# A change to a kernel

A Trainium2 kernel in raw Bass. Each change is traced through the code before it is run; then its result is given, and at the end why.

## The inputs

From the reference program:

~~~python
kernel_name = 'mk_seq_postln_d1_jaxref_r8_cc7ee3'
~~~

The reference program's inputs, by name, type and shape:

~~~text
L0_attn_x: float32 [4, 1024, 128]
L0_attn_Wq: float32 [128, 128]
L0_attn_bq: float32 [128]
L0_attn_Wk: float32 [128, 128]
L0_attn_bk: float32 [128]
L0_attn_Wv: float32 [128, 128]
L0_attn_bv: float32 [128]
L0_attn_Wo: float32 [128, 128]
L0_attn_bo: float32 [128]
L0_attn_phase_modulators: float32 [16, 16]
L0_attn_interference_weights: float32 [16]
L0_ffn_router_w: float32 [128, 9]
L0_ffn_router_b: float32 [9]
L0_ffn_w1: float32 [8, 128, 512]
L0_ffn_w2: float32 [8, 512, 128]
~~~

## The kernel

This version passes the check below. Parts that the changes do not touch are left out, as marked.

~~~python
from contextlib import ExitStack
import numpy as np
import concourse.bass as bass
from concourse import mybir
FP32 = mybir.dt.float32
I32 = mybir.dt.int32
ALU = mybir.AluOpType
ACT = mybir.ActivationFunctionType
AX = mybir.AxisListType
TENSOR_ONLY = (mybir.EngineType.PE,)
VECTOR_ONLY = (mybir.EngineType.DVE,)
P = 128
B, S, E = 4, 1024, 128
H, D, W = 16, 8, 16
NE, F, NR = 8, 512, 9
KT = S // P
HALF = 512
NH = B * H
VC = 32
G = 4
QG = S // G
NCH = 2 * W
CK = KT // 2
SLOTS = 4
GT = 4
NG = B * S // (GT * P)
FC = F // P
TAIL = KT // GT
WC = NE * F // 4
PAIRS = NH // 2
FIRST_PAIR = H // 2
SCALE = 1.0 / np.sqrt(D)
KERR = 2.7e-18 * 1000000.0
EPS = 1e-5
SAFE_SCORE = 9000.0
SAFE_PRODUCT = SAFE_SCORE / (SCALE * D)
MAGIC = 1.5 * 2.0 ** 23
TWO_PI = (6.28125, 0.0019352436065673828, 6.357301884918343e-08)
PI = 3.1415925
RSQRT_SEED = float(0x5F3759DF)
LOG2E = float(np.log2(np.e))
EXP2_ALPHA, EXP2_BETA, EXP2_GAMMA = -1.70058876, 14.93555207, 1.54356314
EXP2_BASE, EXP2_REST = 0.5 * 0.50996422, 0.5 * 0.01353417
EXPONENT, MANTISSA, ONE = 0x7F800000, 0x007FFFFF, 0x3F800000
LOWEST = -(2.0 ** 30)
VSTEPS = 7
START = 1
ROWS = 9
GROUPS = 4
ROW_USE = KT
USES = 2 * KT + 1
QK_LOADS = 16 * 2 * GROUPS
def build(nc, x, wq, bq, wk, bk, wv, bv, wo, bo, pm, iw, rw, rb, w1, w2, out):
    q_dram = nc.dram_tensor("q_scratch", (NH, ROWS, S), FP32, kind="Internal").ap()
    k_dram = nc.dram_tensor("k_scratch", (NH, ROWS, S), FP32, kind="Internal").ap()
    v_dram = nc.dram_tensor("v_scratch", (B, P, KT, E), FP32, kind="Internal").ap()
    att_dram = nc.dram_tensor("att_scratch", (B * S // P, P, E), FP32, kind="Internal").ap()
# ... lines 58 to 60 left out
    with ctx:
        def sb(name, shape, dt=FP32):
            return ctx.enter_context(nc.sbuf_tensor(name, shape, dt))
        def ps(name, shape):
            return ctx.enter_context(nc.psum_tensor(name, shape, FP32))
        def sem(name):
            return ctx.enter_context(nc.semaphore(name))
# ... lines 68 to 91 left out
        vpower = sb("vpower", [P, 2, S])
        vprobs = sb("vprobs", [P, 2, S])
        vbits = sb("vbits", [P, S], I32)
        vmant = ring[:, SLOTS - 1, (CK - 1) * S:CK * S]
# ... lines 96 to 105 left out
        tile_x, tile_att, tile_attT, tile_z, tile_x1, tile_x1T, tile_out = (
            sb(n, [P, E]) for n in ("tile_x", "tile_att", "tile_attT", "tile_z", "tile_x1", "tile_x1T", "tile_out"))
# ... lines 108 to 110 left out
        sc = ps("sc", [P, 2, S])
# ... lines 112 to 117 left out
        def apart(engine):
            engine.nop(nofuse=True)
# ... lines 120 to 132 left out
        CONST_DMAS = 12
        def sync_setup(sp):
            def everywhere(ap, n):
                return ap.rearrange("(o n) -> o n", o=1).to_broadcast([P, n])
# ... lines 137 to 185 left out
        def scalar_setup(act):
            act.wait_ge(scale_step, 5)
            nc.scalar.activation(trig[:, :], trig[:, :], ACT.Sin, scale=0.5).then_inc(sine_ready, 1)
            act.wait_ge(consts_loaded, 16 * CONST_DMAS)
            act.preload_act_table(ACT.Exp)
            with act.Fori(0, B) as b:
                act.wait_ge(q_mm, b + 1)
                act.wait_ge(qkv_stored, 48 * b + START)
                act.wait_ge(peak_made, b + START)
                nc.scalar.activation(qt[:, :], sc[:, 1, :], ACT.Identity, bias=bq_sb[:, 0:1]).then_inc(q_made, 1)
                act.wait_ge(k_mm, b + 1)
                nc.scalar.activation(kt_[:, :], sc[:, 0, :], ACT.Identity, bias=bk_sb[:, 0:1]).then_inc(k_made, 1)
# ... lines 198 to 278 left out
        def stepper(dve, signal, base, counted):
            def then(ins):
                ins.then_inc(signal, 1)
                counted[0] += 1
                dve.wait_ge(signal, base + counted[0])
            return then
        def over_tiles(row, nt):
            n = row.shape[1]
            return row[:, :].rearrange("p (o n) -> p o n", o=1).to_broadcast([P, nt, n])
        def wide(a, nt):
            return a.rearrange("p (t o) -> p t o", o=1).to_broadcast([P, nt, NR])
        def norm_views(a, nt):
            cols = [a[:, i * nt:(i + 1) * nt] for i in range(8, 11)]
            return (a[:, 0:6 * nt].rearrange("p (t s) -> p t s", s=6), a[:, 6 * nt:8 * nt].rearrange("p (t s) -> p t s", s=2), *cols)
        def route_views(a, nt):
            return [a[:, i * NR * nt:(i + 1) * NR * nt].rearrange("p (t r) -> p t r", r=NR) for i in range(7)]
        def layer_norm(then, src, dst, nt, views, dve):
            stats, mv, var_, y_, t_ = views
            src, dst = (a.rearrange("p (t e) -> p t e", e=E) for a in (src, dst))
            for t in range(nt):
                last = nc.vector.bn_stats(stats[:, t, :], src[:, t, :])
            then(last)
            apart(dve)
            for t in range(nt):
                last = nc.vector.bn_aggr(mv[:, t, :], stats[:, t, :])
            then(last)
            then(nc.vector.tensor_scalar(var_, mv[:, :, 1], EPS, None, ALU.add))
            then(nc.vector.tensor_scalar(y_.bitcast(I32), var_.bitcast(I32), -0.5, RSQRT_SEED, ALU.mult, ALU.add))
            for _ in range(4):
                then(nc.vector.tensor_tensor(t_, y_, y_, ALU.mult))
                then(nc.vector.scalar_tensor_tensor(t_, t_, -0.5, var_, ALU.mult, ALU.mult))
                then(nc.vector.scalar_tensor_tensor(y_, t_, 1.5, y_, ALU.add, ALU.mult))
            for t in range(nt):
                last = nc.vector.tensor_scalar(dst[:, t, :], src[:, t, :], mv[:, t, 0:1], y_[:, t:t + 1], ALU.subtract, ALU.mult)
            return last
        def route(then, views, four, nt):
            lg, ex, pr, eq, oh, oh2, gates = views
            m4, s4, r4 = four
            def pick(dst, src):
                then(nc.vector.tensor_reduce(m4, src, axis=AX.X, op=ALU.max))
                then(nc.vector.tensor_tensor(eq, src, wide(m4, nt), ALU.is_equal))
                then(nc.vector.tensor_tensor(eq, eq, over_tiles(rank, nt), ALU.mult))
                then(nc.vector.tensor_reduce(m4, eq, axis=AX.X, op=ALU.max))
                then(nc.vector.tensor_tensor(dst, eq, wide(m4, nt), ALU.is_equal))
            then(nc.vector.tensor_reduce(s4, ex, axis=AX.X, op=ALU.add))
            then(nc.vector.reciprocal(r4, s4))
            then(nc.vector.tensor_tensor(pr, ex, wide(r4, nt), ALU.mult))
            pick(oh, pr)
            then(nc.vector.scalar_tensor_tensor(lg, oh, -2.0, pr, ALU.mult, ALU.add))
            pick(oh2, lg)
            then(nc.vector.tensor_tensor(oh, oh, oh2, ALU.add))
            then(nc.vector.tensor_tensor(gates, oh, pr, ALU.mult))
        t_norm = norm_views(tile_small, 1)
        t_route = route_views(tile_small[:, 11:11 + 7 * NR], 1)
# ... lines 333 to 336 left out
        def load_head(sp, m):
            for g in range(GROUPS):
                rows = slice(g * (P // GROUPS), g * (P // GROUPS) + ROWS)
                sp.dma_start(head_q[rows, :], q_dram[bass.ds(m, 1)].rearrange("o r s -> (o r) s")).then_inc(qk_loaded, 16)
                sp.dma_start(head_k[rows, :], k_dram[bass.ds(m, 1)].rearrange("o r s -> (o r) s")).then_inc(qk_loaded, 16)
        def load_batch(sp, b):
            sp.dma_start(qt[:, :], q_dram[bass.ds(b * H, H), 0:D, :]).then_inc(qk_loaded, 16)
            sp.dma_start(kt_[:, :], k_dram[bass.ds(b * H, H), 0:D, :]).then_inc(qk_loaded, 16)
        def load_v(sp, b):
            sp.dma_start(vv[:, :, :], v_dram[bass.ds(b, 1)].rearrange("o p t e -> p (o t) e")).then_inc(v_loaded, 16)
        def store_att(sp, b):
            for qh in range(2):
                sp.dma_start(att_dram[bass.ds(b * KT + 4 * qh, 4)].rearrange("q p e -> p q e"),
                             att[:, :, :].rearrange("p (qb qh) e -> p qh qb e", qh=2)[:, qh]).then_inc(att_stored, 16)
# ... lines 351 to 353 left out
        vexp_step = sem("vexp_step")
# ... lines 355 to 357 left out
        tr_full, tr_read = sem("tr_full"), sem("tr_read")
        norm_step = sem("norm_step")
        tile_in, tile_weights = sem("tile_in"), [sem("tile_weights_0"), sem("tile_weights_1")]
        tile_attT_ready, tile_attT_made, tile_y = sem("tile_attT_ready"), sem("tile_attT_made"), sem("tile_y")
        tile_x1_made, tile_x1T_ready, tile_x1T_made = sem("tile_x1_made"), sem("tile_x1T_ready"), sem("tile_x1T_made")
        tile_logits, tile_logits_made, tile_exp = sem("tile_logits"), sem("tile_logits_made"), sem("tile_exp")
        tile_hidden, tile_hidden_copied = sem("tile_hidden"), sem("tile_hidden_copied")
        tile_parts = sem("tile_parts")
        tile_gelu, tile_added = sem("tile_gelu"), sem("tile_added")
        tile_step, tile_done, tile_stored, tile_out_free = (
            sem("tile_step"), sem("tile_done"), sem("tile_stored"), sem("tile_out_free"))
        def sync_main(sp):
# ... lines 370 to 380 left out
            def load_weights(sp, cols, k):
                sp.dma_start(tile_w[:, k % 2, :], cols[:, k * WC:(k + 1) * WC]).then_inc(tile_weights[k % 2], 16)
            def tile_loads(i, ahead, values=None):
                sp.wait_ge(tile_x1_made, i + START)
                sp.dma_start(tile_x[:, :], x_tiles[bass.ds(i, 1)].rearrange("o p e -> p (o e)")).then_inc(tile_in, 16)
                sp.dma_start(tile_att[:, :], att_dram[bass.ds(i, 1)].rearrange("o p e -> p (o e)")).then_inc(tile_in, 16)
                sp.wait_ge(tile_parts, 4 * i + START)
                load_weights(sp, w1_cols, 0)
                load_weights(sp, w1_cols, 1)
# ... lines 390 to 402 left out
                for k in range(2):
                    sp.wait_ge(tile_parts, 4 * i + k + 1 + START)
                    load_weights(sp, w2_cols, k + 2)
            for b in range(1, B):
# ... lines 407 to 415 left out
        def put_values(pool, n, values, buf):
            nc.gpsimd.tensor_copy(vh[:, buf, :, 0:D], values).then_inc(vh_copied, 1)
            pool.wait_ge(vh_copied, n + 1)
            apart(pool)
            for j, factor in enumerate((EXP2_BASE, EXP2_REST)):
                last = nc.gpsimd.tensor_scalar(vlast[:, buf, j, 0:D], vh[:, buf, KT - 1, 0:D], factor, None, ALU.mult)
            last.then_inc(vh_ready, 1)
        def copy_values(pool, n, buf):
            pool.wait_ge(v_loaded, 16 * (n // H + 1))
            pool.wait_ge(slot_free, NCH * (n - 1) + SLOTS)
            put_values(pool, n, vv[:, :, bass.ds((n % H) * D, D)], buf)
        def pool_main(pool):
# ... lines 428 to 434 left out
            copy_values(pool, H, 0)
            def store_tile(i, last=False):
                copy_values(pool, 2 * (i + FIRST_PAIR) + 1, 1)
                if not last:
                    copy_values(pool, 2 * (i + FIRST_PAIR) + 2, 0)
                pool.wait_ge(tile_done, i + 1)
                pool.dma_start(out_tiles[bass.ds(i, 1)].rearrange("o p e -> p (o e)"), tile_out[:, :]).then_inc(tile_stored, 16)
                pool.wait_ge(tile_stored, 16 * (i + 1))
                pool.sem_inc(tile_out_free, 1)
# ... lines 444 to 446 left out
        def scalar_main(act):
            act.preload_act_table(ACT.Exp)
            scale_bits = scales[0:1, :].bitcast(I32)
            scale = [act.alloc_register(f"scale_{w2}") for w2 in range(2)]
            def quads(n, first, last):
                with act.Fori(first, last) as quad:
                    for i in range(8):
                        pair, half, w2 = i // 4, (i // 2) % 2, i % 2
                        w, chunk = 4 * quad + 2 * pair + w2, NCH * n + 8 * quad + i
                        if i in (0, 2):
                            act.wait_ge(sc_free, USES * n + ROW_USE + 1 + CK * (half + 1))
                        if half == 0:
                            act.reg_load(scale[w2], scale_bits[:, bass.ds(w * H + n % H, 1)])
                        act.wait_ge(slot_free, chunk + 1)
                        apart(act)
                        cols = CK * S - (S if half == 1 and w2 == 1 else 0)
                        nc.scalar.activation(ring[:, i % SLOTS, 0:cols],
                                             scores[:, bass.ds(n % 2, 1), half * CK:(half + 1) * CK, :].rearrange("p o k s -> p (o k s)")[:, 0:cols],
                                             ACT.Exp, scale=scale[w2]).then_inc(probs_ready, 1)
            with act.Fori(0, H) as n:
                quads(n, 0, 4)
            with act.Fori(0, PAIRS - FIRST_PAIR) as i:
                n = 2 * (i + FIRST_PAIR)
                quads(n, 0, 3)
                act.wait_ge(tile_logits_made, i + 1)
                nc.scalar.activation(t_ex, t_lg, ACT.Exp).then_inc(tile_exp, 1)
                quads(n, 3, 4)
                quads(n + 1, 0, 1)
                act.wait_ge(tile_hidden_copied, 4 * (i + 1))
                nc.scalar.activation(tile_h[:, :], tile_h[:, :], ACT.Gelu).then_inc(tile_gelu, 1)
                act.preload_act_table(ACT.Exp)
                quads(n + 1, 1, 4)
        def slot_of(use):
            return sc[:, use % 2, :]
        def max_tile(pe, m, t, slot_read=None):
            if t == 0:
                pe.wait_ge(qk_loaded, QK_LOADS * (m + 1))
# ... lines 484 to 495 left out
        def broadcast_rowmax(pe, m):
            pe.wait_ge(sc_free, USES * m + KT)
            for t in range(KT):
                last = nc.tensor.matmul(slot_of(ROW_USE)[:, t * P:(t + 1) * P], rowmax[:, t:t + 1].to_broadcast([P, P]),
                                        ident[:, :], start=True, stop=True)
            last.then_inc(sc_full, 1)
        def shifted_tile(pe, m, k):
            use = ROW_USE + 1 + k
            pe.wait_ge(sc_free, USES * m + max(use - 1, ROW_USE + 1))
            for half in range(2):
                first = (2 * (k % 2) + half) * (P // GROUPS)
                cols = slice(half * HALF, (half + 1) * HALF)
                last = nc.tensor.matmul(slot_of(use)[:, cols], head_k[first:first + ROWS, k * P:(k + 1) * P],
                                        head_q[first:first + ROWS, cols], start=True, stop=True)
            last.then_inc(sc_full, 1)
        def weigh_values(pe, n, buf, pair, half):
            if pair == 0 and half == 0:
                pe.wait_ge(vh_ready, n + 1)
            pe.wait_ge(probs_ready, NCH * n + 4 * pair + 2 * half + 2 + START)
            for k in range(CK):
                for g in range(G):
                    qh, w2 = g // 2, g % 2
                    col = k * S + qh * HALF
                    sums = pv[g * VC:(g + 1) * VC, pair % 2, :]
                    if half == 1 and k == CK - 1 and w2 == 1:
                        continue
                    last = nc.tensor.matmul(sums, vh[:, buf, half * CK + k, :], ring[:, 2 * half + w2, col:col + HALF],
                                            start=(half == 0 and k == 0), stop=(half == 1 and k == CK - 1))
            if half == 1:
                for j, (stream, step) in enumerate(((vpower, 2), (vprobs, VSTEPS))):
                    pe.wait_ge(vexp_step, VSTEPS * (8 * n + pair) + step)
                    for qh in range(2):
                        g = 2 * qh + 1
                        last = nc.tensor.matmul(pv[g * VC:(g + 1) * VC, pair % 2, :], vlast[:, buf, j, :],
                                                stream[:, pair % 2, qh * HALF:(qh + 1) * HALF], start=False, stop=(j == 1))
            last.then_inc(slot_free, 2)
        def transpose_numer(pe, n, quad):
            pe.wait_ge(tr_read, 4 * n + quad + START)
            for pair in range(2):
                pe.wait_ge(pv_read, 8 * n + 2 * quad + pair + 1)
                for blk in range(4):
                    last = nc.tensor.transpose(tr[:, pair, blk * P:(blk + 1) * P],
                                               numer[:, pair, blk * P:(blk + 1) * P], ident[:, :])
            last.then_inc(tr_full, 1)
        def tile_attention(pe, i, n):
            pe.wait_ge(tile_in, 32 * (i + 1))
            pe.wait_ge(tr_read, 4 * n + 1 + START)
            nc.tensor.transpose(tr[:, 0, 0:P], tile_att[:, :], ident[:, :]).then_inc(tile_attT_ready, 1)
        def tile_projection(pe, i):
            pe.wait_ge(tile_attT_made, i + 1)
            nc.tensor.matmul(tr[:, 1, 0:E], tile_attT[:, :], wo_sb[:, :], start=True, stop=True).then_inc(tile_y, 1)
        def tile_transpose(pe, i):
            pe.wait_ge(tile_x1_made, i + 1 + START)
            nc.tensor.transpose(tr[:, 0, 0:P], tile_x1[:, :], ident[:, :]).then_inc(tile_x1T_ready, 1)
        def tile_router(pe, i):
            pe.wait_ge(tile_x1T_made, i + 1)
            nc.tensor.matmul(tr[:, 1, 0:NR], tile_x1T[:, :], rw_sb[:, :], start=True, stop=True).then_inc(tile_logits, 1)
        def tile_slice(pe, i, m, k):
            pe.wait_ge(tile_weights[k % 2], 64 * i + 16 * (k // 2 + 1))
            if k == 0:
                pe.wait_ge(sc_free, USES * (m + 1))
            elif k >= 2:
                pe.wait_ge(tile_hidden_copied, 4 * i + k - 1)
            for j in range(2 * FC):
                last = nc.tensor.matmul(sc[:, k % 2, j * P:(j + 1) * P], tile_w[:, k % 2, j * P:(j + 1) * P], tile_x1T[:, :], start=True, stop=True)
            last.then_inc(tile_hidden, 1)
        def tile_part_two(pe, i, m, wi):
            pe.wait_ge(tile_weights[wi % 2], 64 * i + 32 + 16 * (wi // 2 + 1))
            if wi == 0:
                pe.wait_ge(tile_gelu, i + 1)
                pe.wait_ge(sc_free, USES * (m + 1))
            for e in (2 * wi, 2 * wi + 1):
                for c in range(FC):
                    col = (e * FC + c) * P
                    last = nc.tensor.matmul(sc[:, 1, e * P:(e + 1) * P], tile_h[:, col:col + P], tile_w[:, wi % 2, col - wi * WC:col - wi * WC + P],
                                            start=(c == 0), stop=(c == FC - 1))
            last.then_inc(tile_parts, 1)
        def head_products(pe, n, tile_no=None, part=0, more=True):
            buf = 1 if part == 2 else 0
            for quad in range(4):
                for wi in range(4):
                    if quad == 2 and wi == 0 and part == 1 and tile_no is not None:
                        tile_router(pe, tile_no)
                    if wi == 0 and quad:
                        pe.wait_ge(pv_read, 8 * n + 2 * quad - 1)
                    weigh_values(pe, n, buf, 2 * quad + wi // 2, wi % 2)
                    if wi == 0 and quad:
                        if quad == 2 and part == 1 and tile_no is not None:
                            pe.wait_ge(tile_logits_made, tile_no + 1)
                        transpose_numer(pe, n, quad - 1)
                    at = 4 * quad + wi
                    if more:
                        if at == 0 and tile_no is not None:
                            max_tile(pe, n + 1, 0, (tile_hidden_copied, 4 * tile_no + 3) if part == 2 else None)
                            max_tile(pe, n + 1, 1, (tile_hidden_copied, 4 * tile_no + 4) if part == 2 else (tile_added, tile_no + START))
# ... lines 591 to 593 left out
                        elif at == 4:
                            broadcast_rowmax(pe, n + 1)
                        elif 6 <= at < 10:
                            shifted_tile(pe, n + 1, 2 * (at - 6))
                            shifted_tile(pe, n + 1, 2 * (at - 6) + 1)
                    if tile_no is not None and part == 1:
                        if quad == 1 and wi:
                            if wi == 1:
                                tile_attention(pe, tile_no, n)
                            elif wi == 2:
                                tile_projection(pe, tile_no)
                            else:
                                tile_transpose(pe, tile_no)
                        elif 11 <= at < 15:
                            tile_slice(pe, tile_no, n + 1, at - 11)
                    if tile_no is not None and part == 2 and 11 <= at < 15:
                        tile_part_two(pe, tile_no, n + 1 if more else n, at - 11)
            transpose_numer(pe, n, 3)
        def tensor_main(pe):
            for t in range(KT):
                max_tile(pe, 0, t)
            broadcast_rowmax(pe, 0)
            for k in range(KT):
                shifted_tile(pe, 0, k)
            with nc.Fori(0, FIRST_PAIR, engines=TENSOR_ONLY, hint_back_edge=True) as i:
                head_products(pe, 2 * i, part=1)
                head_products(pe, 2 * i + 1, part=2)
            with nc.Fori(0, PAIRS - FIRST_PAIR - 1, engines=TENSOR_ONLY, hint_back_edge=True) as i:
                n = 2 * (i + FIRST_PAIR)
                head_products(pe, n, i, 1)
                head_products(pe, n + 1, i, 2)
            head_products(pe, NH - 2, PAIRS - FIRST_PAIR - 1, 1)
            head_products(pe, NH - 1, PAIRS - FIRST_PAIR - 1, 2, more=False)
        def reduce_max(dve, m, t):
            dve.wait_ge(sc_full, USES * m + t + 1)
            nc.vector.tensor_reduce(rowmax[:, t:t + 1], sc[:, t % 2, :], axis=AX.X, op=ALU.max).then_inc(sc_free, 1)
        def set_row(dve, m):
            dve.wait_ge(sc_full, USES * m + ROW_USE + 1)
            nc.vector.scalar_tensor_tensor(head_q[:, :], sc[:, ROW_USE % 2, :], row_sign[:, 0:1], head_q[:, :],
                                           ALU.mult, ALU.add).then_inc(sc_free, 1)
        def copy_scores(dve, m, k):
            use = ROW_USE + 1 + k
            dve.wait_ge(sc_full, USES * m + use + 1)
            nc.vector.tensor_copy(scores[:, bass.ds(m % 2, 1), k, :].rearrange("p o s -> p (o s)"), sc[:, use % 2, :]).then_inc(sc_free, 1)
        def exponentials(dve, m, pair, first=False):
            base = VSTEPS * (8 * m + pair)
            score = scores[:, bass.ds(m % 2, 1), KT - 1, :].rearrange("p o s -> p (o s)")
            bits, mant, power, probs = vbits[:, :], vmant, vpower[:, pair % 2, :], vprobs[:, pair % 2, :]
            then = stepper(dve, vexp_step, base, [0])
            dve.wait_ge(sc_free, USES * (m + 1))
            if not first:
                dve.wait_ge(vexp_step, base)
            apart(dve)
            then(nc.vector.tensor_scalar(bits, score, scales_log2[:, bass.ds((2 * pair + 1) * H + m % H, 1)], LOWEST, ALU.mult, ALU.max))
            then(nc.vector.tensor_scalar(power.bitcast(I32), bits, EXPONENT, 0x40000000, ALU.bitwise_and, ALU.bitwise_xor))
            then(nc.vector.tensor_scalar(mant.bitcast(I32), bits, MANTISSA, ONE, ALU.bitwise_and, ALU.bitwise_or))
            then(nc.vector.tensor_scalar(bits, bits, EXPONENT | MANTISSA, 0x40000000, ALU.bitwise_and, ALU.bitwise_xor))
            then(nc.vector.scalar_tensor_tensor(probs, mant, EXP2_ALPHA, mant, ALU.add, ALU.mult))
            then(nc.vector.scalar_tensor_tensor(probs, probs, EXP2_BETA, bits.bitcast(FP32), ALU.add, ALU.mult))
            nc.vector.scalar_tensor_tensor(probs, mant, EXP2_GAMMA, probs, ALU.add, ALU.mult).then_inc(vexp_step, 1)
        def copy_numer(dve, n, quad, pair):
            dve.wait_ge(slot_free, SLOTS + NCH * n + 8 * quad + 4 * (pair + 1))
            dve.wait_ge(tr_full, 4 * n + quad + START)
            nc.vector.tensor_copy(numer[:, pair, :], pv[:, pair, :]).then_inc(pv_read, 1)
        def normalise(dve, n, quad):
            dve.wait_ge(tr_full, 4 * n + quad + 1 + START)
            blocks = tr[:, :, :].rearrange("p a (m c) -> p (a m) c", c=VC)
            nc.vector.reciprocal(recip[:, :], blocks[:, :, D]).then_inc(norm_step, 1)
            dve.wait_ge(norm_step, 8 * n + 2 * quad + 1)
            nc.vector.tensor_tensor(coef[:, :], recip[:, :],
                                    wl_wide[:, 2 * quad:2 * quad + 2, :, :].rearrange("p a t w -> p (a t w)"),
                                    ALU.mult).then_inc(norm_step, 1)
            dve.wait_ge(norm_step, 8 * n + 2 * quad + 2)
            nc.vector.tensor_tensor(parts[:, 2 * quad:2 * quad + 2, :, :, :].rearrange("p a t w d -> p (a t w) d"), blocks[:, :, 0:D],
                                    coef[:, :].rearrange("p (g o) -> p g o", o=1).to_broadcast([P, 32, D]),
                                    ALU.mult).then_inc(tr_read, 1)
        def sum_wavelengths(dve, n):
            dve.wait_ge(tr_read, 4 * (n + 1) + START)
            dve.wait_ge(att_stored, 32 * (n // H) + START)
            nc.vector.tensor_reduce(att[:, :, bass.ds((n % H) * D, D)], parts[:, :, :, :, :].rearrange("p a t w d -> p t d a w"),
                                    axis=AX.XY, op=ALU.add).then_inc(att_made, 1)
        def tile_part_one_vector(dve, i, step, then):
            if step == 0:
                dve.wait_ge(tile_in, 32 * (i + 1))
                dve.wait_ge(tile_attT_ready, i + 1)
                nc.vector.tensor_copy(tile_attT[:, :], tr[:, 0, 0:P]).then_inc(tile_attT_made, 1)
                then(nc.vector.tensor_tensor(tile_z[:, :], tile_x[:, :], bo_sb[:, :], ALU.add))
            elif step == 1:
                dve.wait_ge(tile_y, i + 1)
                then(nc.vector.tensor_tensor(tile_z[:, :], tile_z[:, :], tr[:, 1, 0:E], ALU.add))
                layer_norm(then, tile_z[:, :], tile_x1[:, :], 1, t_norm, dve).then_inc(tile_x1_made, 1)
            elif step == 2:
                dve.wait_ge(tile_x1T_ready, i + 1)
                nc.vector.tensor_copy(tile_x1T[:, :], tr[:, 0, 0:P]).then_inc(tile_x1T_made, 1)
            elif step == 3:
                dve.wait_ge(tile_logits, i + 1)
                then(nc.vector.tensor_tensor(t_lg, tr[:, 1, 0:NR].rearrange("p (t r) -> p t r", r=NR), over_tiles(rb_sb, 1), ALU.add))
                then(nc.vector.tensor_reduce(t_four[0], t_lg, axis=AX.X, op=ALU.max))
                nc.vector.tensor_tensor(t_lg, t_lg, wide(t_four[0], 1), ALU.subtract).then_inc(tile_logits_made, 1)
        def copy_hidden(dve, i, k):
            dve.wait_ge(tile_hidden, 4 * i + k + 1)
            if k == 0:
                dve.wait_ge(tile_parts, 4 * i + START)
            nc.vector.tensor_copy(tile_h[:, k * S:(k + 1) * S], sc[:, k % 2, :]).then_inc(tile_hidden_copied, 1)
        def tile_gates(dve, i, then):
            dve.wait_ge(tile_exp, i + 1)
            route(then, t_route, t_four, 1)
            then(nc.vector.scalar_tensor_tensor(tile_z[:, :], tile_x1[:, :], t_route[6][:, 0, NE:NE + 1], tile_x1[:, :], ALU.mult, ALU.add))
        def tile_finish(dve, i, then):
            dve.wait_ge(tile_parts, 4 * (i + 1) + START)
            for e in range(NE - 1):
                then(nc.vector.scalar_tensor_tensor(tile_z[:, :], sc[:, 1, e * P:(e + 1) * P], t_route[6][:, 0, e:e + 1],
                                                    tile_z[:, :], ALU.mult, ALU.add))
            e = NE - 1
            nc.vector.scalar_tensor_tensor(tile_z[:, :], sc[:, 1, e * P:(e + 1) * P], t_route[6][:, 0, e:e + 1],
                                           tile_z[:, :], ALU.mult, ALU.add).then_inc(tile_added, 1)
            dve.wait_ge(tile_added, i + 1 + START)
            dve.wait_ge(tile_out_free, i + START)
            layer_norm(then, tile_z[:, :], tile_out[:, :], 1, t_norm, dve).then_inc(tile_done, 1)
        def vector_head(dve, n, i=None, part=0, then=None, more=True):
            for quad in range(4):
                for wi in range(4):
                    at = 4 * quad + wi
                    if at == 8 and part == 1:
                        tile_part_one_vector(dve, i, 3, then)
                    if wi == 0 and quad:
                        normalise(dve, n, quad - 1)
                    if wi % 2 == 1:
                        copy_numer(dve, n, quad, wi // 2)
                    if more:
                        if at < 4:
                            reduce_max(dve, n + 1, 2 * at)
                            reduce_max(dve, n + 1, 2 * at + 1)
                        elif at == 5:
                            set_row(dve, n + 1)
                        elif 6 <= at < 10:
                            if at == 6:
                                dve.wait_ge(probs_ready, NCH * n + START)
                            copy_scores(dve, n + 1, 2 * (at - 6))
                            copy_scores(dve, n + 1, 2 * (at - 6) + 1)
                    if quad == 1 and wi and part == 1:
                        tile_part_one_vector(dve, i, wi - 1, then)
                    if 11 <= at < 15 and part == 1:
                        copy_hidden(dve, i, at - 11)
                    if at == 14 and part == 2:
                        tile_finish(dve, i, then)
                    if at == 6 and part == 2:
                        tile_gates(dve, i, then)
                    if at % 2 == 1 and at < 15:
                        exponentials(dve, n, at // 2 + 1)
                    elif at == 15 and more:
                        exponentials(dve, n + 1, 0)
            normalise(dve, n, 3)
            sum_wavelengths(dve, n)
        def vector_main(dve):
            for t in range(KT):
                reduce_max(dve, 0, t)
            set_row(dve, 0)
            for k in range(KT):
                copy_scores(dve, 0, k)
            exponentials(dve, 0, 0, first=True)
            with nc.Fori(0, H, engines=VECTOR_ONLY, hint_back_edge=True) as n:
                vector_head(dve, n)
            def pair(i, last):
                n = 2 * (i + FIRST_PAIR)
                counted = [0]
                then = stepper(dve, tile_step, TILE_STEPS * i, counted)
                vector_head(dve, n, i, 1, then)
                vector_head(dve, n + 1, i, 2, then, more=not last)
                assert counted[0] == TILE_STEPS, counted
            with nc.Fori(0, PAIRS - FIRST_PAIR - 1, engines=VECTOR_ONLY, hint_back_edge=True) as i:
                pair(i, False)
            pair(PAIRS - FIRST_PAIR - 1, True)
        TILE_STEPS = 60
        gen_masked, gen_scores, gen_read = sem("gen_masked"), sem("gen_scores"), sem("gen_read")
        gen_step = sem("gen_step")
        gen_sine, gen_exp = sem("gen_sine"), sem("gen_exp")
        gen_angle, gen_shifted = sem("gen_angle"), sem("gen_shifted")
        gen_weighed = sem("gen_weighed")
        gen_tr, gen_tr_read, gen_pv = sem("gen_tr"), sem("gen_tr_read"), sem("gen_pv")
        g_raw, g_s, g_x, g_n, g_t, g_c = (scores[:, 0, i, :] for i in range(6))
# ... lines 775 to 779 left out
        GEN_STEPS = 11
        def sync_general(sp):
            with sp.Fori(0, B) as b:
                sp.wait_ge(att_made, H * KT * b + START)
                load_batch(sp, b)
                load_v(sp, b)
                sp.wait_ge(att_made, H * KT * (b + 1) + START)
                store_att(sp, b)
# ... lines 788 to 805 left out
        def scalar_general(act):
            with act.Fori(0, NH * KT) as j:
                with act.Fori(0, W) as w:
                    act.wait_ge(gen_angle, j * W + w + 1)
                    nc.scalar.activation(g_c, g_t, ACT.Sin, scale=0.5).then_inc(gen_sine, 1)
                    act.wait_ge(gen_shifted, j * W + w + 1)
                    nc.scalar.activation(g_p, g_t, ACT.Exp, bias=g_neg, accum_out=g_z).then_inc(gen_exp, 1)
        def vector_general(dve):
            with dve.Fori(0, NH) as n:
                with dve.Fori(0, KT) as t:
# ... lines 816 to 825 left out
                    with dve.Fori(0, W) as w:
                        dve.wait_ge(gen_read, j + 1)
                        i = j * W + w
                        done = i * GEN_STEPS
                        nc.vector.tensor_scalar(g_s, g_raw, scales[:, bass.ds(w * H + n % H, 1)], None, ALU.mult).then_inc(gen_step, 1)
                        dve.wait_ge(gen_step, done + 1)
                        nc.vector.scalar_tensor_tensor(g_x, g_s, KERR, g_s, ALU.mult, ALU.mult).then_inc(gen_step, 1)
                        dve.wait_ge(gen_step, done + 2)
                        nc.vector.tensor_scalar(g_n, g_x, 1.0 / (2.0 * np.pi), MAGIC, ALU.mult, ALU.add).then_inc(gen_step, 1)
                        dve.wait_ge(gen_step, done + 3)
                        nc.vector.tensor_scalar(g_n, g_n, MAGIC, None, ALU.subtract).then_inc(gen_step, 1)
                        src = g_x
                        for part_no, part in enumerate(TWO_PI):
                            dve.wait_ge(gen_step, done + 4 + part_no)
                            nc.vector.scalar_tensor_tensor(g_t, g_n, -part, src, ALU.mult, ALU.add).then_inc(gen_step, 1)
                            src = g_t
                        dve.wait_ge(gen_step, done + 7)
# ... lines 843 to 845 left out
                        dve.wait_ge(gen_step, done + 8)
                        nc.vector.tensor_scalar(g_x, g_x, -2.0, 1.0, ALU.mult, ALU.add).then_inc(gen_step, 1)
                        dve.wait_ge(gen_step, done + 9)
                        nc.vector.tensor_tensor(g_t, g_s, g_x, ALU.mult).then_inc(gen_step, 1)
                        dve.wait_ge(gen_step, done + 10)
                        nc.vector.tensor_reduce(g_neg, g_t, axis=AX.X, op=ALU.max, negate=True).then_inc(gen_shifted, 1)
                        dve.wait_ge(gen_exp, i + 1)
                        nc.vector.reciprocal(g_max, g_z).then_inc(gen_step, 1)
                        dve.wait_ge(gen_step, done + 11)
                        nc.vector.tensor_tensor(g_coef, g_max, wl_weight[:, bass.ds(w, 1)], ALU.mult).then_inc(gen_weighed, 1)
                        dve.wait_ge(gen_weighed, 2 * i + 1)
                        nc.vector.scalar_tensor_tensor(g_acc, g_p, g_coef, g_acc, ALU.mult, ALU.add).then_inc(gen_weighed, 1)
                        dve.wait_ge(gen_weighed, 2 * i + 2)
                        apart(dve)
                    dve.wait_ge(gen_tr, j + 1 + START)
                    nc.vector.tensor_copy(g_pT, sc[:, 1, :]).then_inc(gen_tr_read, 1)
                    dve.wait_ge(gen_pv, j + 1)
                    dve.wait_ge(att_stored, 32 * (n // H) + START)
# ... lines 864 to 869 left out
        def area(i, n=1):
            return pool_area[:, i * HALF:(i + n) * HALF]
# ... lines 872 to 887 left out
        def sync_ff(sp, groups):
            first = NG - groups
            def load(g):
                sp.dma_start(tiles(xg), x_tiles[bass.ds((g + first) * GT, GT)].rearrange("t p e -> p t e")).then_inc(ff_in, 16)
                sp.dma_start(tiles(ag), att_dram[bass.ds((g + first) * GT, GT)].rearrange("t p e -> p t e")).then_inc(ff_in, 16)
            def store(g):
                sp.dma_start(out_tiles[bass.ds((g + first) * GT, GT)].rearrange("t p e -> p t e"), tiles(yo)).then_inc(ff_stored, 16)
            sp.wait_ge(att_stored, 32 * B + START)
            load(0)
# ... lines 897 to 906 left out
        def hidden(pe, g, e):
            for c in range(FC):
                i = e * FC + c
                if i < 4:
                    pe.wait_ge(ff_gelu, NE * FC * g + START)
                else:
                    pe.wait_ge(ff_gelu, NE * FC * g + i - 3 + START)
                nc.tensor.matmul(sc[:, (i // 2) % 2, (i % 2) * HALF:(i % 2 + 1) * HALF], w1_sb[:, e, c * P:(c + 1) * P], x1T,
                                 start=True, stop=True).then_inc(ff_hidden, 1)
        def expert_out(pe, g, e):
            pe.wait_ge(ff_gelu, NE * FC * g + (e + 1) * FC + START)
            pe.wait_ge(ff_added, (NE * g + e - 1 if e >= 1 else NE * g) + START)
            for t in range(GT):
                for c in range(FC):
                    last = nc.tensor.matmul(tr[:, e % 2, t * P:(t + 1) * P], hT[:, e % 2, c, t * P:(t + 1) * P], w2_sb[:, e, c, :],
                                            start=(c == 0), stop=(c == FC - 1))
            last.then_inc(ff_expert, 1)
# ... lines 924 to 947 left out
        def scalar_ff(act, groups):
            with act.Fori(0, groups) as g:
                act.wait_ge(ff_logits_made, g + 1)
                nc.scalar.activation(ex, lg, ACT.Exp).then_inc(ff_exp, 1)
                for i in range(NE * FC):
                    act.wait_ge(ff_hidden, NE * FC * g + i + 1)
                    if i // FC >= 2 and i % FC == 0:
                        act.wait_ge(ff_expert, NE * g + i // FC - 1 + START)
                    elif i % FC == 0:
                        act.wait_ge(ff_expert, NE * g + START)
                    nc.scalar.activation(hT[:, (i // FC) % 2, i % FC, :], sc[:, (i // 2) % 2, (i % 2) * HALF:(i % 2 + 1) * HALF],
                                         ACT.Gelu).then_inc(ff_gelu, 1)
# ... lines 960 to 995 left out
        FF_STEPS = 53
        @block.sync
        def _(sp):
            sync_setup(sp)
            sp.wait_ge(qkv_stored, 48 * B + START)
            sp.wait_ge(flag_ready, 1)
            safe = sp.value_load(flag[0:1, 0:1], min_val=0, max_val=1)
            with sp.If(safe == 1):
                sync_main(sp)
                sync_ff(sp, TAIL)
            with sp.Else():
                sync_general(sp)
                sync_ff(sp, NG)
        @block.gpsimd
        def _(pool):
            pool_setup(pool)
            pool.wait_ge(flag_ready, 1)
            safe = pool.value_load(flag[0:1, 0:1], min_val=0, max_val=1)
            with pool.If(safe == 1):
                pool_main(pool)
            with pool.Else():
                pool.nop()
        @block.scalar
        def _(act):
            scalar_setup(act)
            act.wait_ge(flag_ready, 1)
            safe = act.value_load(flag[0:1, 0:1], min_val=0, max_val=1)
            with act.If(safe == 1):
                scalar_main(act)
                scalar_ff(act, TAIL)
            with act.Else():
                scalar_general(act)
                scalar_ff(act, NG)
        @block.tensor
        def _(pe):
            tensor_setup(pe)
            pe.wait_ge(flag_ready, 1)
            safe = pe.value_load(flag[0:1, 0:1], min_val=0, max_val=1)
            with pe.If(safe == 1):
                tensor_main(pe)
                tensor_ff(pe, TAIL)
            with pe.Else():
                tensor_general(pe)
                tensor_ff(pe, NG)
        @block.vector
        def _(dve):
            vector_setup(dve)
            dve.wait_ge(flag_ready, 1)
            safe = dve.value_load(flag[0:1, 0:1], min_val=0, max_val=1)
            with dve.If(safe == 1):
                vector_main(dve)
                vector_ff(dve, TAIL)
            with dve.Else():
                vector_general(dve)
                vector_ff(dve, NG)
_INS = ["L0_attn_x", "L0_attn_Wq", "L0_attn_bq", "L0_attn_Wk", "L0_attn_bk", "L0_attn_Wv", "L0_attn_bv",
        "L0_attn_Wo", "L0_attn_bo", "L0_attn_phase_modulators", "L0_attn_interference_weights",
        "L0_ffn_router_w", "L0_ffn_router_b", "L0_ffn_w1", "L0_ffn_w2"]
def lay_out(name, a):
    a = np.asarray(a)
    if name == "L0_ffn_w1":
        a = a.transpose(1, 0, 2)
    elif name == "L0_ffn_w2":
        a = a.reshape(NE, FC, P, E).transpose(2, 0, 1, 3)
    return np.ascontiguousarray(a)
def kernel(**inputs):
# ... lines 1062 to 1065 left out
    for name in _INS:
        a = lay_out(name, inputs[name])
        arrays[f"in_{name}"] = a
        args.append(nc.dram_tensor(f"in_{name}", a.shape, mybir.dt.from_np(a.dtype), kind="ExternalInput").ap())
    args.append(nc.dram_tensor("out", (B, S, E), FP32, kind="ExternalOutput").ap())
# ... lines 1071 to 1074 left out
~~~

## The check

Each version is built for the chip and then run in the instruction-level simulator with its race detector on. The run must end, and the outputs must be finite and agree with the reference within bounds. A version can fail by a data race, a semaphore race, a deadlock, NaN or inf, wrong values, a read of memory that it has not written, or a refusal by the build. The simulator fills memory that was never written with NaN and refuses most reads of bytes that still belong to an earlier tile.

## Change 1, to the kernel above

~~~diff
--- before.py
+++ after.py
@@ -467,11 +467,10 @@
                 quads(n, 0, 4)
             with act.Fori(0, PAIRS - FIRST_PAIR) as i:
                 n = 2 * (i + FIRST_PAIR)
-                quads(n, 0, 3)
+                quads(n, 0, 4)
+                quads(n + 1, 0, 1)
                 act.wait_ge(tile_logits_made, i + 1)
                 nc.scalar.activation(t_ex, t_lg, ACT.Exp).then_inc(tile_exp, 1)
-                quads(n, 3, 4)
-                quads(n + 1, 0, 1)
                 act.wait_ge(tile_hidden_copied, 4 * (i + 1))
                 nc.scalar.activation(tile_h[:, :], tile_h[:, :], ACT.Gelu).then_inc(tile_gelu, 1)
                 act.preload_act_table(ACT.Exp)
@@ -541,13 +540,15 @@
             pe.wait_ge(tile_in, 32 * (i + 1))
             pe.wait_ge(tr_read, 4 * n + 1 + START)
             nc.tensor.transpose(tr[:, 0, 0:P], tile_att[:, :], ident[:, :]).then_inc(tile_attT_ready, 1)
-        def tile_projection(pe, i):
+        def tile_projection(pe, i, n):
+            pe.wait_ge(tr_read, 4 * n + 2 + START)
             pe.wait_ge(tile_attT_made, i + 1)
             nc.tensor.matmul(tr[:, 1, 0:E], tile_attT[:, :], wo_sb[:, :], start=True, stop=True).then_inc(tile_y, 1)
         def tile_transpose(pe, i):
             pe.wait_ge(tile_x1_made, i + 1 + START)
             nc.tensor.transpose(tr[:, 0, 0:P], tile_x1[:, :], ident[:, :]).then_inc(tile_x1T_ready, 1)
-        def tile_router(pe, i):
+        def tile_router(pe, i, n):
+            pe.wait_ge(tr_read, 4 * n + 3 + START)
             pe.wait_ge(tile_x1T_made, i + 1)
             nc.tensor.matmul(tr[:, 1, 0:NR], tile_x1T[:, :], rw_sb[:, :], start=True, stop=True).then_inc(tile_logits, 1)
         def tile_slice(pe, i, m, k):
@@ -574,14 +575,14 @@
             buf = 1 if part == 2 else 0
             for quad in range(4):
                 for wi in range(4):
-                    if quad == 2 and wi == 0 and part == 1 and tile_no is not None:
-                        tile_router(pe, tile_no)
                     if wi == 0 and quad:
                         pe.wait_ge(pv_read, 8 * n + 2 * quad - 1)
                     weigh_values(pe, n, buf, 2 * quad + wi // 2, wi % 2)
                     if wi == 0 and quad:
-                        if quad == 2 and part == 1 and tile_no is not None:
-                            pe.wait_ge(tile_logits_made, tile_no + 1)
+                        if part == 1 and tile_no is not None and quad == 2:
+                            pe.wait_ge(tile_attT_made, tile_no + 1)
+                        if part == 1 and tile_no is not None and quad == 3:
+                            pe.wait_ge(tile_x1T_made, tile_no + 1)
                         transpose_numer(pe, n, quad - 1)
                     at = 4 * quad + wi
                     if more:
@@ -597,17 +598,20 @@
                             shifted_tile(pe, n + 1, 2 * (at - 6))
                             shifted_tile(pe, n + 1, 2 * (at - 6) + 1)
                     if tile_no is not None and part == 1:
-                        if quad == 1 and wi:
-                            if wi == 1:
-                                tile_attention(pe, tile_no, n)
-                            elif wi == 2:
-                                tile_projection(pe, tile_no)
-                            else:
-                                tile_transpose(pe, tile_no)
-                        elif 11 <= at < 15:
-                            tile_slice(pe, tile_no, n + 1, at - 11)
-                    if tile_no is not None and part == 2 and 11 <= at < 15:
-                        tile_part_two(pe, tile_no, n + 1 if more else n, at - 11)
+                        if at == 5:
+                            tile_attention(pe, tile_no, n)
+                        elif at == 9:
+                            tile_projection(pe, tile_no, n)
+                        elif at == 11:
+                            tile_transpose(pe, tile_no)
+                        elif at == 13:
+                            tile_router(pe, tile_no, n)
+                        if at >= 12:
+                            tile_slice(pe, tile_no, n + 1, at - 12)
+                    if tile_no is not None and part == 2 and 10 <= at < 14:
+                        tile_part_two(pe, tile_no, n + 1 if more else n, at - 10)
+            if part == 1 and tile_no is not None:
+                pe.wait_ge(tile_logits_made, tile_no + 1)
             transpose_numer(pe, n, 3)
         def tensor_main(pe):
             for t in range(KT):
@@ -635,10 +639,10 @@
             use = ROW_USE + 1 + k
             dve.wait_ge(sc_full, USES * m + use + 1)
             nc.vector.tensor_copy(scores[:, bass.ds(m % 2, 1), k, :].rearrange("p o s -> p (o s)"), sc[:, use % 2, :]).then_inc(sc_free, 1)
-        def exponentials(dve, m, pair, first=False):
+        def exponents(dve, m, pair, first=False):
             base = VSTEPS * (8 * m + pair)
             score = scores[:, bass.ds(m % 2, 1), KT - 1, :].rearrange("p o s -> p (o s)")
-            bits, mant, power, probs = vbits[:, :], vmant, vpower[:, pair % 2, :], vprobs[:, pair % 2, :]
+            bits, power = vbits[:, :], vpower[:, pair % 2, :]
             then = stepper(dve, vexp_step, base, [0])
             dve.wait_ge(sc_free, USES * (m + 1))
             if not first:
@@ -646,11 +650,16 @@
             apart(dve)
             then(nc.vector.tensor_scalar(bits, score, scales_log2[:, bass.ds((2 * pair + 1) * H + m % H, 1)], LOWEST, ALU.mult, ALU.max))
             then(nc.vector.tensor_scalar(power.bitcast(I32), bits, EXPONENT, 0x40000000, ALU.bitwise_and, ALU.bitwise_xor))
-            then(nc.vector.tensor_scalar(mant.bitcast(I32), bits, MANTISSA, ONE, ALU.bitwise_and, ALU.bitwise_or))
-            then(nc.vector.tensor_scalar(bits, bits, EXPONENT | MANTISSA, 0x40000000, ALU.bitwise_and, ALU.bitwise_xor))
-            then(nc.vector.scalar_tensor_tensor(probs, mant, EXP2_ALPHA, mant, ALU.add, ALU.mult))
-            then(nc.vector.scalar_tensor_tensor(probs, probs, EXP2_BETA, bits.bitcast(FP32), ALU.add, ALU.mult))
-            nc.vector.scalar_tensor_tensor(probs, mant, EXP2_GAMMA, probs, ALU.add, ALU.mult).then_inc(vexp_step, 1)
+            then(nc.vector.tensor_scalar(vmant.bitcast(I32), bits, MANTISSA, ONE, ALU.bitwise_and, ALU.bitwise_or))
+            nc.vector.tensor_scalar(bits, bits, EXPONENT | MANTISSA, 0x40000000, ALU.bitwise_and, ALU.bitwise_xor).then_inc(vexp_step, 1)
+        def polynomials(dve, m, pair):
+            base = VSTEPS * (8 * m + pair)
+            probs = vprobs[:, pair % 2, :]
+            dve.wait_ge(vexp_step, base + 4)
+            then = stepper(dve, vexp_step, base, [4])
+            then(nc.vector.scalar_tensor_tensor(probs, vmant, EXP2_ALPHA, vmant, ALU.add, ALU.mult))
+            then(nc.vector.scalar_tensor_tensor(probs, probs, EXP2_BETA, vbits.bitcast(FP32)[:, :], ALU.add, ALU.mult))
+            nc.vector.scalar_tensor_tensor(probs, vmant, EXP2_GAMMA, probs, ALU.add, ALU.mult).then_inc(vexp_step, 1)
         def copy_numer(dve, n, quad, pair):
             dve.wait_ge(slot_free, SLOTS + NCH * n + 8 * quad + 4 * (pair + 1))
             dve.wait_ge(tr_full, 4 * n + quad + START)
@@ -699,14 +708,16 @@
             dve.wait_ge(tile_exp, i + 1)
             route(then, t_route, t_four, 1)
             then(nc.vector.scalar_tensor_tensor(tile_z[:, :], tile_x1[:, :], t_route[6][:, 0, NE:NE + 1], tile_x1[:, :], ALU.mult, ALU.add))
+        def add_experts(dve, i, wi, then):
+            dve.wait_ge(tile_parts, 4 * i + wi + 1 + START)
+            for e in (2 * wi, 2 * wi + 1):
+                ins = nc.vector.scalar_tensor_tensor(tile_z[:, :], sc[:, 1, e * P:(e + 1) * P], t_route[6][:, 0, e:e + 1],
+                                                     tile_z[:, :], ALU.mult, ALU.add)
+                if e < NE - 1:
+                    then(ins)
+                else:
+                    ins.then_inc(tile_added, 1)
         def tile_finish(dve, i, then):
-            dve.wait_ge(tile_parts, 4 * (i + 1) + START)
-            for e in range(NE - 1):
-                then(nc.vector.scalar_tensor_tensor(tile_z[:, :], sc[:, 1, e * P:(e + 1) * P], t_route[6][:, 0, e:e + 1],
-                                                    tile_z[:, :], ALU.mult, ALU.add))
-            e = NE - 1
-            nc.vector.scalar_tensor_tensor(tile_z[:, :], sc[:, 1, e * P:(e + 1) * P], t_route[6][:, 0, e:e + 1],
-                                           tile_z[:, :], ALU.mult, ALU.add).then_inc(tile_added, 1)
             dve.wait_ge(tile_added, i + 1 + START)
             dve.wait_ge(tile_out_free, i + START)
             layer_norm(then, tile_z[:, :], tile_out[:, :], 1, t_norm, dve).then_inc(tile_done, 1)
@@ -714,8 +725,6 @@
             for quad in range(4):
                 for wi in range(4):
                     at = 4 * quad + wi
-                    if at == 8 and part == 1:
-                        tile_part_one_vector(dve, i, 3, then)
                     if wi == 0 and quad:
                         normalise(dve, n, quad - 1)
                     if wi % 2 == 1:
@@ -731,18 +740,21 @@
                                 dve.wait_ge(probs_ready, NCH * n + START)
                             copy_scores(dve, n + 1, 2 * (at - 6))
                             copy_scores(dve, n + 1, 2 * (at - 6) + 1)
-                    if quad == 1 and wi and part == 1:
-                        tile_part_one_vector(dve, i, wi - 1, then)
-                    if 11 <= at < 15 and part == 1:
-                        copy_hidden(dve, i, at - 11)
-                    if at == 14 and part == 2:
+                    if at in TILE_SLOTS and part == 1:
+                        tile_part_one_vector(dve, i, TILE_SLOTS.index(at), then)
+                    if at >= 12 and part == 1:
+                        copy_hidden(dve, i, at - 12)
+                    if 10 <= at < 14 and part == 2:
+                        add_experts(dve, i, at - 10, then)
+                    pair = at // 2 + 1
+                    if pair < 8:
+                        (exponents if at % 2 == 0 else polynomials)(dve, n, pair)
+                    elif more:
+                        (exponents if at % 2 == 0 else polynomials)(dve, n + 1, 0)
+                    if at == 4 and part == 2:
+                        tile_gates(dve, i, then)
+                    if at == 13 and part == 2:
                         tile_finish(dve, i, then)
-                    if at == 6 and part == 2:
-                        tile_gates(dve, i, then)
-                    if at % 2 == 1 and at < 15:
-                        exponentials(dve, n, at // 2 + 1)
-                    elif at == 15 and more:
-                        exponentials(dve, n + 1, 0)
             normalise(dve, n, 3)
             sum_wavelengths(dve, n)
         def vector_main(dve):
@@ -751,7 +763,8 @@
             set_row(dve, 0)
             for k in range(KT):
                 copy_scores(dve, 0, k)
-            exponentials(dve, 0, 0, first=True)
+            exponents(dve, 0, 0, first=True)
+            polynomials(dve, 0, 0)
             with nc.Fori(0, H, engines=VECTOR_ONLY, hint_back_edge=True) as n:
                 vector_head(dve, n)
             def pair(i, last):
@@ -765,6 +778,7 @@
                 pair(i, False)
             pair(PAIRS - FIRST_PAIR - 1, True)
         TILE_STEPS = 60
+        TILE_SLOTS = (5, 10, 11, 13)
         gen_masked, gen_scores, gen_read = sem("gen_masked"), sem("gen_scores"), sem("gen_read")
         gen_step = sem("gen_step")
         gen_sine, gen_exp = sem("gen_sine"), sem("gen_exp")
~~~

### Trace

1. The diff, in order.
- `scalar_main`: the logits Exp moves behind `quads(n, 0, 4)` and `quads(n + 1, 0, 1)`; touches `t_ex`, `t_lg`, `tile_exp`.
- `tile_projection` and `tile_router`: gain `n` and waits on `tr_read`, `4n+2+START` and `4n+3+START`; `tr[:, 1]`.
- `head_products`: router and `tile_logits_made` waits leave quad 2; waits on `tile_attT_made` and `tile_x1T_made` come before `transpose_numer`; tile steps at 5, 9, 11, 13; slices at 12-15; part two at 10-13; a `tile_logits_made` wait before the last transpose.
- `exponentials`: split into `exponents` (4 steps) and `polynomials` (3 steps); `vbits`, `vmant`, `vpower`, `vprobs`, `vexp_step`.
- `tile_finish`: its expert sums move to `add_experts`, two experts per part; `sc[:, 1]`, `tile_z`, `tile_parts`, `tile_added`.
- `vector_head`: tile steps by `TILE_SLOTS = (5, 10, 11, 13)`, hidden copies at 12-15, sums at 10-13, gates at 4, finish at 13.
- `vector_main`: calls the two halves for head 0.

2. ScalarE order. Can Exp wait for something that waits for Exp? `quads(n + 1, 0, 1)` ends at chunk `32(n+1)+7` and needs `slot_free` of `32(n+1)+8`. With the 4 initial slots that means pair 0 of head n+1 is weighed, TensorE's at 1 in part 2. TensorE gets there after `tile_logits_made`, which VectorE gives at 13 of part 1 with no need of `tile_exp`. The first `tile_exp` wait is `tile_gates` at 4 of part 2, after everything pair 0 needs: `exponents(n+1, 0)` is at 14 and `polynomials` at 15 of part 1. No cycle. Gelu follows on `tile_hidden_copied` 4(i+1), complete at 15 of part 1.

3. Part 1, first tile: n=8, i=0. At 5, `tile_attention` waits `tr_read` 33+START, from `normalise(8, 0)` at 4. VectorE's step 0 at 5 copies it. At 8 TensorE waits `tile_attT_made` 1 before overwriting `tr`. At 9 projection waits `tr_read` 34+START, given by `normalise(8, 1)` at VectorE's 8. VectorE reads `tile_y` at 10 and makes `tile_x1`; TensorE transposes at 11 after `tile_x1_made`; VectorE copies at 11. At 12 TensorE waits `tile_x1T_made` before `transpose_numer(8, 2)`. Its `pv_read` 70 comes from `copy_numer` at 11, which VectorE does before step 2. No wait points backwards.

4. Router. At 13 it waits `tr_read` 35+START, from `normalise(8, 2)` at 12, which precedes `copy_hidden` 0 there. VectorE's step 3 at 13 stands after `copy_numer(8, 3, 0)`, which needs only the weighing TensorE has issued before the router. The closing `tile_logits_made` wait keeps `transpose_numer(8, 3)` from overwriting logits still being read. i=3 and i=11 give the same differences, since the counts move by head and by tile.

5. Slices, at 12-15. k=0 waits `sc_free` 17*(m+1), reached by the copies at 6-9; `tile_x1T` was waited for at the same at. k=2 waits for copy 0, k=3 for copy 1. The next head's max tiles wait for copies 2 and 3 at `4*tile_no + 3` and `+ 4`. Closed by those lines. Weight reload waits lie partly in lines left out of `sync_main`; nothing is assumed of them.

6. Split exponentials. Could `vpower` be overwritten under TensorE? At 2p-2 pair p is written; its previous reader, pair p-2, weighs at 2p-3, and `copy_numer` at 2p-3 waits that pair's full `slot_free`. For at 14, pair 0 of the next head reuses pair 6's half, read at 13 and waited for at 13. `vmant` lies in columns 3*S:4*S of slot 3, which ScalarE cuts off and TensorE skips. `exponents` waits `vexp_step` base, `polynomials` base+4; 4+3 is the 7 of `VSTEPS`. `vbits.bitcast(FP32)` is called on the handle; the printed lines cast slices, and whether a handle takes it is builder behaviour left open.

7. VectorE step counts. The sums give seven `then` calls for e=0..6 and `tile_added` for e=7, so the 60 of `TILE_STEPS` is kept. Gates at 4 write `tile_z` before the sum at 10, and finish at 13 waits `tile_added`. `TILE_SLOTS` is bound before the blocks call `vector_head`.

8. Part 2 progress, n=9, i=0. TensorE's at 11 needs pair 5's polynomials from VectorE's 9, not its 10. At 12 it needs `copy_numer` of 11, which precedes `add_experts(1)`. At 13 it needs pair 6's polynomials from 11. VectorE's add at each at waits for the part TensorE issues in the same at. No deadlock.

9. Is each part's PSUM free for VectorE while the next part is written? The Trainium skill's PSUM page gives 2 KiB, 512 FP32, per bank, and warns that a TensorE write and a VectorE read in the same bank and quadrant collide even at disjoint columns. `sc` has 2*1024 FP32; with whole banks, `sc[:, 1, 0:512]` holds experts 0-3 and `512:1024` experts 4-7. So wi=0 and wi=1 share a bank, wi=2 and wi=3 the other.
VectorE: `dve.wait_ge(tile_parts, 4 * i + wi + 1 + START)`, so at wi=0 it reads columns 0:256 as soon as part 0 is done. Before the change it waited for all four.
TensorE at 11: `weigh_values(n, ..., 5, 1)` waits `probs_ready` and `vexp_step` of pair 5, met by VectorE's 9. `tile_part_two` wi=1 waits only `tile_weights[1]`; the `sc_free` wait is under `if wi == 0`. Then it writes columns 256:512 of the same bank, all 128 partitions. Nothing there waits for the add of at 10.

10. Does another line order it? The first TensorE wait that implies the add of 10 is `pv_read` for `copy_numer` of 11, in `transpose_numer` at 12, after part 1 is issued. The weights for wi=1 are gated in `sync_main`; its printed waits on `tile_parts` for w2 load the later slices k+2, and `tile_parts` is TensorE's own. The lines for the first two w2 loads are left out, but the sums signal only `tile_step` and `tile_added`.

11. Second pair. TensorE at 13 writes experts 6, 7 after waiting for pair 6's polynomials from VectorE's 11. VectorE's `add_experts(2)` at 12 reads experts 4, 5 in that bank. Also unordered. Between at 11 and 12 the banks differ, so that pair is harmless. By bytes alone all columns are disjoint, and the completed sums keep their data through a later `start=True`, which clears bits only.

12. Forecast: no cycle and no wrong count was found. The fault met first is the PSUM bank shared by a VectorE read of part 0 and TensorE's write of part 1, with no wait between them, first in tile 0. It is a conflict by bank and not by byte, so a pass remains possible if only bytes are compared. A data race of the bank kind is the likelier result.

Verdict before the run: it fails with a data race (chance of passing: 35 in 100).

### Result

The version failed with a data race.

~~~text
PsumBankConflict: PSUM bank conflict (core 0): PE WRITE(sc) and the earlier DVE READ(sc) both use PSUM bank 6, partitions 0-31, and nothing orders them: the earlier instruction is DVE instruction #1766 and engine PE is only synchronized with DVE instructions through #1764.
Prior Instruction I-7414 : DVE TensorScalarPtr wait:S[tile_step]>=R[DVE_tmp_7411] out=[dt.float32@tile_z_set:[[128, 128], [1, 128]]] in=[dt.float32@sc_set+1152:[[2048, 128], [1, 128]], dt.float32@tile_small_set+66:[[96, 128], [1, 1]], dt.float32@tile_z_set:[[128, 128], [1, 128]]] op0=AluOpType.mult reverse0=False op1=AluOpType.add reverse1=False apply_transpose=False is_tensor_scalar_addr=False is_scalar_tensor_tensor=True is_tensor_tensor_scan=False negate_second_output=False  update:S[tile_step]++1
Current Instruction I-3998 :  PE Matmult wait:S[tile_weights_1]>=R[PE_tmp_3951] out=[dt.float32@sc_set+1280:[[2048, 128], [1, 128]]] in=[dt.float32@tile_w_set+1024:[[2048, 128], [1, 128]], dt.float32@tile_h_set+1024:[[4096, 128], [1, 128]]] start_tensor_calc=True stop_tensor_calc=False tile_size=(128, 128) tile_position=(0, 0) 
~~~

## Trying a fix

Step 9 found this. VectorE reads `sc_set+1152`, expert 1, while TensorE writes `sc_set+1280`, expert 2; both use bank 6, waiting only on `tile_weights_1`. Step 11's pair is the same slip. Parts 1 and 3 need the preceding sum's `tile_step`: 39 and 43 within the tile.

~~~diff
--- before.py
+++ after.py
@@ -566,4 +566,6 @@
                 pe.wait_ge(tile_gelu, i + 1)
                 pe.wait_ge(sc_free, USES * (m + 1))
+            elif wi % 2 == 1:
+                pe.wait_ge(tile_step, TILE_STEPS * i + 37 + 2 * wi)
             for e in (2 * wi, 2 * wi + 1):
                 for c in range(FC):
~~~

Part one takes 20 steps and the gates 17, so the sums of experts 1 and 5 bring 39 and 43. Seven sums and 16 norm steps complete 60. Those sums wait on `tile_parts` only up to parts 0 and 2, already issued, as is what VectorE waits for on its way to them, so no cycle appears. Expert 2's and expert 6's later increments follow the new waits. A miscount, or a fault hidden behind this one in left-out lines, is the remaining risk; it looks small. Chance of passing: 84 in 100.

The patched version passed the check.

The run passed, with the race detector on, so the two new waits are accepted together; neither was tested alone, and the patched version was not run on a chip. It cures the fault and keeps the split sums. What it gives up is TensorE writing part 1 or 3 while VectorE still sums part 0 or 2. The sums of part 1 may still overlap part 2, whose bank is another.

## Why change 1 failed

The deciding rule is from the Trainium skill's PSUM page: two engines need an order between them in one bank and quadrant, even at disjoint columns. Before the change, `tile_finish` waited for `4 * (i + 1) + START`, so all four parts were written before the first sum. On a chip, accesses that overlap in time raise an error and mostly return wrong data (not run).

The trace in hindsight. Steps 9 and 10 decided it, reaching exactly the pair that the message prints. Step 3's "n=8, i=0" is false: `FIRST_PAIR` is 8 and n = 2 * (i + FIRST_PAIR), so n is 16. Its 33, 34 and "`pv_read` 70" become 65, 66 and 134, and step 4's "35+START" becomes 67+START. Step 8's "n=9, i=0" should be n=17. The orderings argued there do not depend on n. Step 4's "needs only the weighing" leaves out a wait: `copy_numer` at 13 also waits for `tr_full`, which `transpose_numer` at 12 gives. TensorE issues that before the router too, so the order holds.

Step 6's doubt about `vbits.bitcast(FP32)` is settled: the version built and ran. Step 11's second pair, experts 4 and 5 read against experts 6 and 7 written, was not reported, since the run stopped at the first; the patched version orders it with the wait for 43 within the tile. Steps 5 and 10 noted left-out `sync_main` lines without resting on them.

To carry over. When a reader's wait on a whole PSUM result is split into waits on its parts, compare the parts with the 2 KiB banks: a part that shares its bank and quadrant with a part TensorE may still write needs an order between the two, even at disjoint columns.
